# Conditioned top-2 mixture-of-experts layer with SiLU-gated experts and residual add

A Trainium2 kernel in raw Bass, and a series of changes to it. Each change is traced through the code, then its result is given.

Each token block is multiplied by conditioning matrices that the Pool queue gathers and the vector engine places as diagonal blocks in `arena`, while TensorE forms router logits and the vector engine picks the top two experts. The weights of the eight experts pass through stages, in `w_res` for the first seven and in `arena` for the last, where `squares`, `sum_lanes`, `scale_w`, `high` and `low` turn them into scaled fp16 high and low halves. Conditioned rows are split in the same way, stored to `x2s`, gathered per expert tile, run through gate, up, SiLU and down products, and added into `out` over a residual copy. `arena`, `w_res` and the row buffers are reused by several phases. The SP, Pool, scalar, TensorE and vector queues run independently and are ordered only by counted semaphore waits.

## The inputs

The reference program's inputs, by name, type and shape:

~~~text
x: float32 [64, 64, 512]
itok_B_1_198: int32 [64]
L0_cond_weights: float32 [200, 64, 64]
L0_ffn_gate_w: float32 [8, 512]
L0_ffn_gate_proj: float32 [8, 352, 512]
L0_ffn_up_proj: float32 [8, 352, 512]
L0_ffn_down_proj: float32 [8, 512, 352]
~~~

## The kernel

This version passes the check below. Parts that the changes do not touch are left out, as marked.

~~~python
from contextlib import ExitStack
import concourse.bass as bass
from concourse import mybir
P = 128
ALU = mybir.AluOpType
ACT = mybir.ActivationFunctionType
AX = mybir.AxisListType
F32 = mybir.dt.float32
BF16 = mybir.dt.bfloat16
F16 = mybir.dt.float16
I32 = mybir.dt.int32
TOPK = 2
GROUP = 4
XSLOTS = 4
BIG = 1.0e30
PRODUCTS = ((0, 0), (0, 1), (1, 0))
MANT = float(1 << 23)
N2_MIN = 67 * MANT
S_EXP = 205 * MANT
INV_EXP = 49 * MANT
def wait(eng, sem, count):
    if not isinstance(count, int) or count > 0:
        eng.wait_ge(sem, count)
def adaln_moe(nc, x, xT, cond, cond_w, gate_w, weights, F, out):
    N, T = x.shape
    C = cond_w.shape[1]
    E, W = weights.shape[0], weights.shape[2]
    KD = T // P
    NT = N // P
    NG = NT // GROUP
    FC = -(-F // P)
    FR = F - (FC - 1) * P
    TILES = TOPK * NT + E - 1
    META = T
    GU, DN = KD * 2 * F, FC * T
    ROW = T + 16
    assert 2 * C == P and KD * P == T and NG == E == 8 and FC == 3 and (TILES - 3) % XSLOTS == 0
    x2s = nc.dram_tensor("x2s", [N + P, ROW], F32, kind="Internal")
    with ExitStack() as ctx:
        def sb(name, shape, dt=F32):
            return ctx.enter_context(nc.sbuf_tensor(name, shape, dt))
        def sem(name):
            return ctx.enter_context(nc.semaphore(name))
        bank = [ctx.enter_context(nc.psum_tensor(f"bank{i}", [P, 512], F32)) for i in range(8)]
        before = sb("before", [P, P], BF16)
        ones = sb("ones", [P, P], BF16)
        ones_f = sb("ones_f", [P, NT * E])
        ident_h = sb("ident_h", [P, P], F16)
        lane = sb("lane", [P, 1])
        lane_pad = sb("lane_pad", [P, 1])
        rev_e = sb("rev_e", [P, NT, E])
        iota_e = sb("iota_e", [P, E])
        iota_r = sb("iota_r", [P, P], BF16)
        iota_q = sb("iota_q", [P, TILES + 1], BF16)
        iota_j = sb("iota_j", [P, TILES + 1])
        tile_m = sb("tile_m", [P, TOPK, NT])
        idx_lane = sb("idx_lane", [P, 1])
        cond_f = sb("cond_f", [P, NT])
        cond_i = sb("cond_i", [P, NT], I32)
        spare = sb("spare", [P, FC * P + F])
        zero_row = spare[:, 0:ROW]
        gw_sb = sb("gw_sb", [P, KD, E])
        w_res = sb("w_res", [P, E * W])
        w_16 = w_res[:, :].bitcast(F16)
        HN = NT // 2
        QW = TILES + 1
        A1 = max(NT * P, W)
        A2 = A1 + (HN * P + 3 * HN * QW) // 2
        A3 = A2 + 4 * NT * E
        arena = sb("arena", [P, max(A3 + 3 * NT * E, A1 + GROUP * P + W, A1 + 8 * T + QW * E)])
        w_last = arena[:, 0:W]
        XT_SLOTS = 4
        X0 = E * W - XT_SLOTS * GROUP * T
        def x_slot(g):
            return (g, 1) if g < 2 else (2 + g % 2, g // 2)
        w_pick = [arena[:, A1 + s * GROUP * C:A1 + (s + 1) * GROUP * C].rearrange("p (g c) -> p g c", c=C)
                  for s in range(2)]
        w_dump = arena[:, A1 + GROUP * P:A1 + GROUP * P + W]
        rows = [sb(f"rows{s}", [P, GROUP, ROW]) for s in range(2)]
        pick_idx = [sb(f"pick_idx{s}", [P, GROUP], I32) for s in range(2)]
        xT_in = [rows[s][:, :, :].rearrange("p g t -> p (g t)")[:, 0:KD * GROUP * P]
                 .rearrange("p (c n) -> p c n", c=KD) for s in range(2)]
        xg_sb = sb("xg_sb", [P, NT, E])
        n2_x = sb("n2_x", [P, GROUP])
        k_x = sb("k_x", [P, GROUP], I32)
        s_x = sb("s_x", [P, GROUP], I32)
        n2_w = sb("n2_w", [P, 2])
        k_w = sb("k_w", [P, 2], I32)
        s_w = [sb(f"s_w{s}", [P, 2], I32) for s in range(2)]
        inv_w = sb("inv_w", [P, 2, E], I32)
        inv_t = sb("inv_t", [P, 2, TILES + 1])
        lg, lg2, eq, cand = [arena[:, A2 + i * NT * E:A2 + (i + 1) * NT * E].rearrange("p (n e) -> p n e", e=E)
                             for i in range(4)]
        top = sb("top", [P, TOPK, NT])
        first = sb("first", [P, NT])
        gap = sb("gap", [P, NT])
        gap_e = sb("gap_e", [P, NT])
        den = sb("den", [P, NT])
        tw = sb("tw", [P, TOPK, NT])
        tw_all = sb("tw_all", [P, NT, E])
        hot = [sb(f"hot{k}", [P, NT, E]) for k in range(TOPK)]
        member = sb("member", [P, E, NT], BF16)
        tot, cum = arena[:, A3:A3 + E * NT], arena[:, A3 + E * NT:A3 + 2 * E * NT]
        slots = tot
        n_end = sb("n_end", [P, E])
# ... lines 106 to 110 left out
        off = sb("off", [P, E])
        prod = arena[:, A3 + 2 * E * NT:A3 + 3 * E * NT].rearrange("p (n e) -> p n e", e=E)
        entry = sb("entry", [P, TOPK * NT])
        entry_i = sb("entry_i", [P, TOPK * NT], I32)
# ... lines 115 to 118 left out
        ent_t = sb("ent_t", [P, TOPK * NT], BF16)
        one_hots = arena[:, A1:A2].bitcast(BF16)
        hot_r = one_hots[:, 0:HN * P].rearrange("p (n r) -> p n r", r=P)
        hot_q, val_t, val_p = [one_hots[:, HN * P + i * HN * QW:HN * P + (i + 1) * HN * QW]
                               .rearrange("p (n q) -> p n q", q=QW) for i in range(3)]
        list_f = sb("list_f", [P, QW])
        list_i = sb("list_i", [P, QW], I32)
        over = arena[:, A2:A2 + QW * E].rearrange("p (q e) -> p q e", e=E)
        picked = arena[:, A1 + 8 * T:A1 + 8 * T + QW * E].rearrange("p (q e) -> p q e", e=E)
        exp_f = sb("exp_f", [P, QW])
        exp_i = sb("exp_i", [P, QW], I32)
        exp_hot = sb("exp_hot", [P, QW, E], BF16)
        xg = [rows[0][:, s, :] for s in range(XSLOTS)]
        g_idx = [sb(f"g_idx{s}", [P, 1], I32) for s in range(XSLOTS)]
        s_idx = sb("s_idx", [P, 1], I32)
        xgT = [arena[:, A1 + s * T:A1 + (s + 1) * T].bitcast(F16).rearrange("p (v c n) -> p v c n", v=2, c=KD)
               for s in range(2)]
        sg = [arena[:, A1 + (2 + s) * T:A1 + (2 + s) * T + F] for s in range(2)]
        h = [arena[:, A1 + (4 + s) * T:A1 + (4 + s) * T + F] for s in range(2)]
        sq = arena[:, A1 + 6 * T:A1 + 6 * T + F]
        h_half = [arena[:, A1 + 7 * T:A1 + 8 * T].bitcast(F16)[:, 0:2 * F].rearrange("p (v f) -> p v f", v=2),
                  spare[:, FC * P:FC * P + F].bitcast(F16).rearrange("p (v f) -> p v f", v=2)]
        hT = [spare[:, 0:FC * P].bitcast(F16), rows[1][:, 2, 0:FC * P].bitcast(F16)]
# ... lines 142 to 150 left out
        X_BANKS = 6
# ... lines 152 to 154 left out
        ps_rank, ps_tot = bank[7][:, 0:E * NT], bank[7][:, E * NT:2 * E * NT]
        ps_list = bank[7][:, 0:2 * QW]
        ps_g, ps_u = bank[0:2], bank[2:4]
        ps_y = bank[4:6]
# ... lines 159 to 168 left out
        xT_ld = [sem(f"xT_ld{s}") for s in range(2)]
        x_ld = [sem(f"x_ld{s}") for s in range(XT_SLOTS)]
        pick_ld = [sem(f"pick_ld{s}") for s in range(2)]
        rows_st = [sem(f"rows_st{s}") for s in range(2)]
        x_st = sem("x_st")
        w_ld = [sem(f"w_ld{s}") for s in range(2)]
        w_sq = sem("w_sq")
        n2_ps = sem("n2_ps")
        w_scale = sem("w_scale")
# ... lines 178 to 183 left out
        xg_done = sem("xg_done")
        x2_ps = sem("x2_ps")
        x2_hi = sem("x2_hi")
        x2_lo = sem("x2_lo")
# ... lines 188 to 216 left out
        k_step = sem("k_step")
        inv_done = sem("inv_done")
        scy_done = sem("scy_done")
        y_done = sem("y_done")
        y_st = sem("y_st")
        POOL_CONSTS = 11
        block = ctx.enter_context(nc.Block())
        @block.sync
        def _(sp):
            sp.dma_start(gw_sb[:, :, :], gate_w).then_inc(gw_in, 16)
            def load_xT(g):
                wait(sp, xg_ps, g - 1)
                sp.dma_start(xT_in[g % 2], xT[:, g * GROUP * P:(g + 1) * GROUP * P]
                             .rearrange("(c p) n -> p c n", p=P)).then_inc(xT_ld[g % 2], 16)
            def load_x(g):
                slot, _ = x_slot(g)
                if g >= XT_SLOTS:
                    sp.wait_ge(x2_ps, (g - 1) * GROUP)
                at = X0 + slot * GROUP * T
                sp.dma_start(w_res[:, at:at + GROUP * T].rearrange("p (i t) -> p i t", t=T),
                             x[g * GROUP * P:(g + 1) * GROUP * P, :].rearrange("(i p) t -> p i t", p=P))\
                    .then_inc(x_ld[slot], 16)
            def load_w(e):
                stage = w_res[:, (e + 1) * W:(e + 2) * W] if e < E - 1 else w_last
                wait(sp, w_sq, e - 1)
                sp.dma_start(stage, weights[e]).then_inc(w_ld[e % 2], 16)
            def store(g):
                s = g % 2
                sp.wait_ge(x2_hi, (g + 1) * GROUP)
                sp.wait_ge(x2_lo, (g + 1) * GROUP)
                sp.wait_ge(meta_done, g + 1)
                sp.dma_start(x2s[bass.ds(g * GROUP * P, GROUP * P), :]
                             .rearrange("(i p) t -> p i t", p=P), rows[s][:, :, :]).then_inc(rows_st[s], 16)
            def residual(i):
                sp.dma_start(out[i * (N // 4):(i + 1) * (N // 4), :], x[i * (N // 4):(i + 1) * (N // 4), :])\
                    .then_inc(x_st, 16)
            load_xT(0)
            for g in range(1, NG):
                load_xT(g)
                if g < 6:
                    load_w(g - 1)
            for g in range(XT_SLOTS):
                load_x(g)
            load_x(4)
            load_w(5)
            store(0)
            load_x(5)
            store(1)
            load_x(6)
            store(2)
            residual(0)
            load_x(7)
            store(3)
            residual(1)
            store(4)
            residual(2)
            store(5)
            sp.wait_ge(x2_ps, NT)
            load_w(6)
            load_w(7)
            store(6)
            store(7)
            residual(3)
            sp.wait_ge(zeroed, 1)
            sp.dma_start(x2s[N:N + P, :], zero_row).then_inc(pads_out, 16)
            sp.dma_start(out[N:N + P, :], zero_row[:, 0:T]).then_inc(pads_out, 16)
        @block.gpsimd
        def _(pool):
            dmas = pool.alloc_register("dmas")
            pool.reg_mov(dmas, 0)
            def stand():
                pool.sem_inc(indexed, 1)
            pool.memset(ident_h[:, :], 0.0).then_inc(zeroed, 1)
            pool.memset(before[:, :], 1.0).then_inc(zeroed, 1)
            pool.memset(ones[:, :], 1.0).then_inc(consts, 1)
            pool.iota(lane[:, :], [[0, 1]], base=0, channel_multiplier=1,
                      allow_small_or_imprecise_dtypes=True).then_inc(consts, 1)
            pool.iota(lane_pad[:, :], [[0, 1]], base=N, channel_multiplier=1,
                      allow_small_or_imprecise_dtypes=True).then_inc(consts, 1)
            pool.iota(rev_e[:, :, :], [[0, NT], [-1, E]], base=E, channel_multiplier=0,
                      allow_small_or_imprecise_dtypes=True).then_inc(consts, 1)
            pool.iota(iota_e[:, :], [[1, E]], base=0, channel_multiplier=0,
                      allow_small_or_imprecise_dtypes=True).then_inc(consts, 1)
            pool.iota(iota_r[:, :], [[1, P]], base=0, channel_multiplier=0,
                      allow_small_or_imprecise_dtypes=True).then_inc(consts, 1)
            pool.iota(iota_q[:, :], [[1, QW]], base=0, channel_multiplier=0,
                      allow_small_or_imprecise_dtypes=True).then_inc(consts, 1)
            pool.iota(iota_j[:, :], [[1, QW]], base=0, channel_multiplier=0,
                      allow_small_or_imprecise_dtypes=True).then_inc(consts, 1)
            pool.iota(tile_m[:, :, :], [[0, TOPK], [1, NT]], base=-NT, channel_multiplier=0,
# ... lines 307 to 313 left out
            def pick(g, s, n):
                wait(pool, pick_ld[s], n * 16 * GROUP)
                wait(pool, diag_done, g - 1)
                pool.tensor_copy(pick_idx[s][:, :], cond_i[:, bass.ds(g * GROUP, GROUP)]).then_inc(idx_copied, 1)
                wait(pool, idx_copied, g + 1)
                stand()
                for i in range(GROUP):
                    pool.indirect_dma_start(
                        out=w_pick[s][:, i, :], out_offset=None, in_=cond_w,
                        in_offset=bass.IndirectOffsetOnAxis(ap=pick_idx[s][:, i:i + 1], axis=0),
                    ).then_inc(pick_ld[s], 16)
# ... lines 325 to 329 left out
            for half in range(2 * TOPK):
                pool.wait_ge(eq_done, half + 1)
                wait(pool, list_ps, half * 2 * HN)
                for val, ent in ((val_t, ent_t), (val_p, ent_v)):
                    ins = pool.tensor_tensor(val, hot_q, ent[:, half * HN:(half + 1) * HN].unsqueeze(2)
                                             .to_broadcast([P, HN, QW]), ALU.mult)
                ins.then_inc(hot_done, 1)
            pool.wait_ge(list_done, 1)
# ... lines 338 to 340 left out
            def gather(j, u, copies):
                pool.tensor_copy(g_idx[u][:, :], list_i[:, bass.ds(j, 1)]).then_inc(pool_idx, 1)
                pool.wait_ge(pool_idx, copies)
                stand()
                pool.indirect_dma_start(
                    out=xg[u], out_offset=None, in_=x2s[:, :],
                    in_offset=bass.IndirectOffsetOnAxis(ap=g_idx[u][:, :], axis=0)).then_inc(xg_ld[u], 16)
            def scatter(j, s, copies):
                wait(pool, y_st, 16 * j)
                pool.tensor_copy(s_idx[:, :], list_i[:, bass.ds(j, 1)]).then_inc(pool_idx, 1)
                pool.wait_ge(pool_idx, copies)
                pool.wait_ge(y_done, j + 1)
                stand()
                pool.indirect_dma_start(
                    out=out[:, :], out_offset=bass.IndirectOffsetOnAxis(ap=s_idx[:, :], axis=0),
                    in_=y[s], in_offset=None, compute_op=ALU.add).then_inc(y_st, 16)
            def step(j, u, more):
                scatter(j, u % 2, XSLOTS + 2 * j + 1)
                if more:
                    pool.wait_ge(xT_ps, j + 1)
                    pool.wait_ge(sc_done, j + 1)
                    pool.wait_ge(tw_done, j + 1)
                    gather(j + XSLOTS, u, XSLOTS + 2 * j + 2)
# ... lines 364 to 380 left out
        def _(act):
            with nc.allow_non_contiguous_dma(reason="ids of every other batch entry"):
                for b in range(2):
                    act.dma_start(cond_i[b * C:(b + 1) * C, :], cond[b:b + 1, :].to_broadcast([C, NT])).then_inc(cond_in, 16)
            def squares(e, s, n, stage, dump):
                act.wait_ge(w_ld[s], (n + 1) * 16)
                wait(act, w_scale, e)
                act.activation(dump[0], stage[0], ACT.Square, accum_out=n2_w[:, 0:1])
                act.activation(dump[1], stage[1], ACT.Square, accum_out=n2_w[:, 1:2]).then_inc(w_sq, 1)
            def exp(half):
                act.wait_ge(gap_done, half + 1)
                part = slice(half * HN, (half + 1) * HN)
                act.activation(gap_e[:, part], gap[:, part], ACT.Exp).then_inc(gap_exp, 1)
            def planes(e, v):
                at = e * (2 * W) + v * W
                return w_16[:, bass.ds(at, GU)], w_16[:, bass.ds(at + GU, DN)]
            def stage_of(e):
                return w_res[:, bass.ds((e + 1) * W, GU)], w_res[:, bass.ds((e + 1) * W + GU, DN)]
            def place_of(e):
                return w_res[:, bass.ds(e * W, GU)], w_res[:, bass.ds(e * W + GU, DN)]
            def high(e, s, stage):
                act.wait_ge(w_scale, e + 1)
                wait(act, w_lo, e)
                for m in range(2):
                    hi = act.activation(planes(e, 0)[m], stage[m], ACT.Copy, scale=s_w[s][:, m:m + 1].bitcast(F32))
                hi.then_inc(w_hi, 1)
            dump = w_dump[:, 0:GU], w_dump[:, GU:W]
            for g in range(NG):
                act.wait_ge(xg_ps, g + 1)
                act.activation(xg_sb[:, g * GROUP:(g + 1) * GROUP, :], ps_xg[g % 2], ACT.Copy).then_inc(xg_done, 1)
                if 3 <= g:
                    high(g - 3, (g - 3) % 2, stage_of(g - 3))
                if g == 6:
                    exp(0)
                if 2 <= g < 7:
                    squares(g - 2, g % 2, (g - 2) // 2, stage_of(g - 2), dump)
            def row_squares(g):
                s = g % 2
                wait(act, x_scale, g)
                wait(act, rows_st[s], g // 2 * 16)
                if g < 2:
                    act.wait_ge(xg_ps, NG)
                for i in range(GROUP):
                    t = g * GROUP + i
                    act.wait_ge(x2_ps, t + 1)
                    act.activation(rows[s][:, i, 0:T], ps_x2[t % X_BANKS][:, :], ACT.Square,
                                   accum_out=n2_x[:, i:i + 1]).then_inc(x_sq, 1)
            def row_high(g):
                act.wait_ge(x_scale, g + 1)
                for i in range(GROUP):
                    act.activation(rows[g % 2][:, i, 0:T // 2].bitcast(F16), ps_x2[(g * GROUP + i) % X_BANKS][:, :],
                                   ACT.Copy, scale=s_x[:, i:i + 1].bitcast(F32)).then_inc(x2_hi, 1)
            for g in range(NG):
                row_squares(g)
                if g == 0:
                    exp(1)
                row_high(g)
                if g == 4:
                    act.wait_ge(w_lo, 5)
                    squares(5, 1, 2, stage_of(5), place_of(5))
                if g == 5:
                    high(5, 1, stage_of(5))
            act.wait_ge(w_lo, E - 2)
            squares(E - 2, 0, E // 2 - 1, stage_of(E - 2), place_of(E - 2))
            high(E - 2, 0, stage_of(E - 2))
            last = w_last[:, 0:GU], w_last[:, GU:W]
            act.wait_ge(list_done, 1)
            squares(E - 1, 1, E // 2 - 1, last, dump)
            high(E - 1, 1, last)
            def evac_x(j, s):
                act.wait_ge(xT_ps, j + 1)
                act.activation(xgT[s], ps_xT, ACT.Copy).then_inc(xT_done, 1)
            def evac_h(j, s):
                act.wait_ge(hT_ps, j + 1)
                full = 2 * (FC - 1) * P
                act.activation(hT[s][:, 0:full], ps_hT[:, 0:full], ACT.Copy).then_inc(hT_done, 1)
                act.activation(hT[s][0:FR, full:full + 2 * P], ps_hT[0:FR, full:full + 2 * P],
                               ACT.Copy).then_inc(hT_done, 1)
            def hidden(j, s):
                wait(act, h_done, j - 1)
                act.wait_ge(sc_done, j + 1)
                act.wait_ge(gu_ps, j + 1)
                act.activation(sg[s], ps_g[s][:, 0:F], ACT.Silu, scale=sc_gu[s][:, 0:1]).then_inc(sg_done, 1)
                act.wait_ge(h_done, j + 1)
                act.activation(sq, h[s], ACT.Square, accum_out=n2_h[s][:, 0:1]).then_inc(h_sq, 1)
                act.wait_ge(h_scale, j + 1)
                act.activation(h_half[s][:, 0, :], h[s], ACT.Copy,
                               scale=s_h[s][:, 0:1].bitcast(F32)).then_inc(h_hi, 1)
            def step(j, u, last=False):
                s = u % 2
                if u:
                    wait(act, y_ps, j - 2)
                    evac_h(j - 1, 1 - s)
                if not last:
                    wait(act, gu_ps, j)
                    evac_x(j + 1, 1 - s)
                hidden(j, s)
# ... lines 478 to 488 left out
        def _(pe):
            pe.wait_ge(gw_in, 16)
            def sum_lanes(e):
                pe.wait_ge(w_sq, e + 1)
                wait(pe, w_scale, e)
                pe.matmul(ps_n2, ones_f[:, 0:P], n2_w[:, :], start=True, stop=True).then_inc(n2_ps, 1)
            def router(g):
                s = g % 2
                pe.wait_ge(xT_ld[s], (g // 2 + 1) * 16)
                wait(pe, xg_done, g - 1)
                for i in range(GROUP):
                    for c in range(KD):
                        mm = pe.matmul(ps_xg[s][:, i, :], xT_in[s][:, c, i * P:(i + 1) * P], gw_sb[:, c, :],
                                       start=(c == 0), stop=(c == KD - 1))
                mm.then_inc(xg_ps, 1)
            def logits(g):
                pe.wait_ge(xg_done, g + 1)
                pe.wait_ge(diag_done, g + 1)
                half, first_tile = g // (NG // 2), g % (NG // 2) * GROUP
                for i in range(GROUP):
                    t = g * GROUP + i
                    mm = pe.matmul(ps_lg[half][:, first_tile + i, :], arena[:, t * P:(t + 1) * P], xg_sb[:, t, :],
                                   start=True, stop=True)
                mm.then_inc(lg_ps, 1)
            for g in range(NG):
                router(g)
                if g > 0:
                    logits(g - 1)
                if 2 <= g < 7:
                    sum_lanes(g - 2)
            logits(NG - 1)
            def condition(g):
                slot, loads = x_slot(g)
                pe.wait_ge(x_ld[slot], loads * 16)
                for i in range(GROUP):
                    t = g * GROUP + i
                    at = X0 + (slot * GROUP + i) * T
                    wait(pe, x2_hi, t - X_BANKS + 1)
                    wait(pe, x2_lo, t - X_BANKS + 1)
                    pe.matmul(ps_x2[t % X_BANKS][:, :], arena[:, t * P:(t + 1) * P], w_res[:, at:at + T],
                              start=True, stop=True).then_inc(x2_ps, 1)
            pe.wait_ge(xg_done, NG)
            condition(0)
            pe.wait_ge(routed, 2)
            mem = member[:, :, :].rearrange("p e n -> p (e n)")
            pe.matmul(ps_rank, before[:, :], mem, start=True, stop=True)
            pe.matmul(ps_tot, ones[:, :], mem, start=True, stop=True).then_inc(ranks_ps, 1)
            def list_half(half):
                pe.wait_ge(hot_done, half + 1)
                for t in range(HN):
                    for v, val in enumerate((val_p, val_t)):
                        pe.matmul(ps_list[:, v * QW:(v + 1) * QW], hot_r[:, t, :], val[:, t, :],
                                  start=(half == 0 and t == 0 and v == 0),
                                  stop=(half == 3 and t == HN - 1), skip_group_check=True).then_inc(list_ps, 1)
            for g in range(1, NG):
# ... lines 544 to 546 left out
                if g == 5:
                    sum_lanes(5)
            list_half(3)
            sum_lanes(E - 2)
            sum_lanes(E - 1)
            pe.wait_ge(list_done, 1)
            def transpose_x(j, u, n):
                pe.wait_ge(xg_ld[u % XSLOTS], 16 * (n + 1))
                wait(pe, xT_done, j)
                halves = xg[u % XSLOTS][:, 0:T].bitcast(F16)
                for v in range(2):
                    for c in range(KD):
                        tr = pe.transpose(ps_xT[:, v, c, :], halves[:, v * T + c * P:v * T + (c + 1) * P], ident_h[:, :])
                tr.then_inc(xT_ps, 1)
            def gate_up(j, s, at, chunks):
                if 0 in chunks:
                    pe.wait_ge(xT_done, j + 1)
                    wait(pe, h_done, j - 1)
                for c in chunks:
                    for n, (vx, vw) in enumerate(PRODUCTS):
                        for b, ps in ((0, ps_g), (1, ps_u)):
                            mm = pe.matmul(ps[s][:, 0:F], xgT[s][:, vx, c, :],
                                           w_16[:, bass.ds(at + vw * W + (2 * c + b) * F, F)],
                                           start=(c == 0 and n == 0), stop=(c == KD - 1 and n == len(PRODUCTS) - 1))
                if KD - 1 in chunks:
                    mm.then_inc(gu_ps, 1)
            def transpose_h(j, s):
                pe.wait_ge(h_hi, j + 1)
                pe.wait_ge(h_lo, j + 1)
                wait(pe, hT_done, 2 * j)
                for c in range(FC):
                    w = P if c < FC - 1 else FR
                    for v in range(2):
                        tr = pe.transpose(ps_hT[0:w, (2 * c + v) * P:(2 * c + v + 1) * P],
                                          h_half[s][:, v, c * P:c * P + w], ident_h[:, :])
                tr.then_inc(hT_ps, 1)
            def down(j, s, at):
                pe.wait_ge(hT_done, 2 * (j + 1))
                wait(pe, y_done, j - 1)
                for c in range(FC):
                    w = P if c < FC - 1 else FR
                    for n, (vh, vw) in enumerate(PRODUCTS):
                        mm = pe.matmul(ps_y[s][:, :], hT[s][0:w, (2 * c + vh) * P:(2 * c + vh + 1) * P],
                                       w_16[0:w, bass.ds(at + vw * W + GU + c * T, T)],
                                       start=(c == 0 and n == 0), stop=(c == FC - 1 and n == len(PRODUCTS) - 1))
                mm.then_inc(y_ps, 1)
            def weights_of(j):
                return pe.value_load(exp_i[0:1, bass.ds(j, 1)], min_val=0, max_val=E - 1) * (2 * W)
            def step(j, u, n_next, last=False):
                s = u % 2
                at = weights_of(j)
                gate_up(j, s, at, range(0, KD - 1))
                if u:
                    transpose_h(j - 1, 1 - s)
                if not last:
                    transpose_x(j + 1, u + 1, n_next)
                gate_up(j, s, at, range(KD - 1, KD))
                if u:
                    down(j - 1, 1 - s, weights_of(j - 1))
# ... lines 606 to 619 left out
        def _(dve):
            done = [0]
            def link(ins, base=0):
                done[0] += 1
                ins.then_inc(rt, 1)
                dve.wait_ge(rt, base + done[0])
# ... lines 626 to 632 left out
            dve.tensor_scalar(cond_i[:, :], cond_f[:, :], float(C), idx_lane[:, 0:1], ALU.mult,
                              ALU.add).then_inc(idx_ready, 2)
            link(dve.memset(arena[:, 0:NT * P], 0.0))
            def scale(n2_bits, k, s_bits, inv_bits, lk):
                lk(dve.tensor_scalar(k, n2_bits, N2_MIN, MANT, ALU.max, ALU.add))
                lk(dve.tensor_scalar(k, k, 24, None, ALU.logical_shift_right))
                lk(dve.tensor_scalar(s_bits, k, -MANT, S_EXP, ALU.mult, ALU.add))
                lk(dve.tensor_scalar(inv_bits, k, MANT, INV_EXP, ALU.mult, ALU.add))
            def scale_w(e, s):
                lk = link
                dve.wait_ge(n2_ps, e + 1)
                wait(dve, w_lo, e - 1)
                scale(ps_n2.bitcast(I32), k_w[:, :], s_w[s][:, :], inv_w[:, :, bass.ds(e, 1)].rearrange("p m e -> p (m e)"), lk)
                dve.sem_inc(w_scale, 1)
            def low(e, s, stage, parts=(0, 1)):
                dve.wait_ge(w_hi, e + 1)
                for m in parts:
                    lo, w = ((0, GU), (GU, DN))[m]
                    at = e * (2 * W) + lo
                    ins = dve.scalar_tensor_tensor(out=w_16[:, bass.ds(at + W, w)], in0=stage[m],
                                                   scalar=s_w[s][:, m:m + 1].bitcast(F32), in1=w_16[:, bass.ds(at, w)],
                                                   op0=ALU.mult, op1=ALU.subtract)
                if 1 in parts:
                    ins.then_inc(w_lo, 1)
            def stage_of(e):
                return w_res[:, bass.ds((e + 1) * W, GU)], w_res[:, bass.ds((e + 1) * W + GU, DN)]
            def diagonal(g, s, n):
                dve.wait_ge(pick_ld[s], (n + 1) * 16 * GROUP)
                for b in range(2):
                    c = slice(b * C, (b + 1) * C)
                    blocks = arena[c, bass.ds(g * GROUP * P, GROUP * P)].rearrange("p (i n) -> p i n", n=P)[:, :, c]
                    copy = dve.tensor_copy(blocks, w_pick[s][c, :, :])
                copy.then_inc(diag_done, 1)
            def spread(a):
                return a.unsqueeze(2).to_broadcast([P, HN, E])
            def top_two(half):
                part = slice(half * HN, (half + 1) * HN)
                dve.wait_ge(lg_ps, (half + 1) * NG // 2)
                link(dve.tensor_copy(lg[:, part, :], ps_lg[half]))
                src = lg
                for k in range(TOPK):
                    link(dve.tensor_reduce(top[:, k, part], src[:, part, :], AX.X, ALU.max))
                    link(dve.tensor_tensor(eq[:, part, :], src[:, part, :], spread(top[:, k, part]), ALU.is_equal))
                    link(dve.tensor_tensor(cand[:, part, :], eq[:, part, :], rev_e[:, part, :], ALU.mult))
                    link(dve.tensor_reduce(first[:, part], cand[:, part, :], AX.X, ALU.max))
                    link(dve.tensor_tensor(hot[k][:, part, :], rev_e[:, part, :], spread(first[:, part]), ALU.is_equal))
                    if k == 0:
                        link(dve.scalar_tensor_tensor(out=lg2[:, part, :], in0=hot[k][:, part, :], scalar=-BIG,
                                                      in1=lg[:, part, :], op0=ALU.mult, op1=ALU.add))
                        src = lg2
                dve.tensor_tensor(gap[:, part], top[:, 1, part], top[:, 0, part], ALU.subtract).then_inc(gap_done, 1)
                dve.tensor_tensor(member[:, :, part].rearrange("p e n -> p n e"), hot[0][:, part, :], hot[1][:, part, :],
                                  ALU.add).then_inc(routed, 1)
            def softmax(half):
                part = slice(half * HN, (half + 1) * HN)
                dve.wait_ge(gap_exp, half + 1)
                link(dve.tensor_scalar(den[:, part], gap_e[:, part], 1.0, None, ALU.add))
                link(dve.reciprocal(tw[:, 0, part], den[:, part]))
                link(dve.tensor_tensor(tw[:, 1, part], gap_e[:, part], tw[:, 0, part], ALU.mult))
                link(dve.tensor_tensor(eq[:, part, :], hot[0][:, part, :], spread(tw[:, 0, part]), ALU.mult))
                link(dve.tensor_tensor(cand[:, part, :], hot[1][:, part, :], spread(tw[:, 1, part]), ALU.mult))
                link(dve.tensor_tensor(tw_all[:, part, :], eq[:, part, :], cand[:, part, :], ALU.add))
            for g in range(NG):
                if 3 <= g:
                    low(g - 3, (g - 3) % 2, stage_of(g - 3))
                diagonal(g, g % 2, g // 2)
                if 2 <= g < 7:
                    scale_w(g - 2, g % 2)
                if g == 5:
                    top_two(0)
                if g == 7:
                    softmax(0)
            dve.wait_ge(xg_ps, NG)
            for s in range(2):
                link(dve.memset(rows[s][:, :, META + E + 1:ROW], 0.0))
            top_two(1)
            def row_scale(g):
                s = g % 2
                dve.wait_ge(x_sq, (g + 1) * GROUP)
                wait(dve, rows_st[s], g // 2 * 16)
                wait(dve, x2_lo, g * GROUP)
                scale(n2_x[:, :].bitcast(I32), k_x[:, :], s_x[:, :], rows[s][:, :, META + E].bitcast(I32), link)
                dve.sem_inc(x_scale, 1)
                dve.tensor_copy(rows[s][:, :, META:META + E],
                                tw_all[:, g * GROUP:(g + 1) * GROUP, :]).then_inc(meta_done, 1)
            def row_low(g):
                for i in range(GROUP):
                    t = g * GROUP + i
                    dve.wait_ge(x2_hi, t + 1)
                    dve.scalar_tensor_tensor(out=rows[g % 2][:, i, T // 2:T].bitcast(F16), in0=ps_x2[t % X_BANKS][:, :],
                                             scalar=s_x[:, i:i + 1].bitcast(F32),
                                             in1=rows[g % 2][:, i, 0:T // 2].bitcast(F16),
                                             op0=ALU.mult, op1=ALU.subtract).then_inc(x2_lo, 1)
# ... lines 726 to 758 left out
            def one_hot(half):
                wait(dve, hot_done, half)
                wait(dve, list_ps, half * 2 * HN)
                for out_m, iota, ent, w in ((hot_q, iota_q, ent_q, QW), (hot_r, iota_r, ent_r, P)):
                    eq_ins = dve.tensor_tensor(out_m, iota[:, :].unsqueeze(1).to_broadcast([P, HN, w]),
                                               ent[:, half * HN:(half + 1) * HN].unsqueeze(2)
                                               .to_broadcast([P, HN, w]), ALU.is_equal)
                eq_ins.then_inc(eq_done, 1)
            one_hot(0)
            row_low(0)
            link(dve.tensor_tensor(over, iota_j[:, :].unsqueeze(2).to_broadcast([P, QW, E]),
                                   t_end[:, :].unsqueeze(1).to_broadcast([P, QW, E]), ALU.is_ge))
            link(dve.tensor_reduce(exp_f[:, :], over, AX.X, ALU.add))
            link(dve.tensor_scalar(exp_f[:, :], exp_f[:, :], float(E - 1), None, ALU.min))
            link(dve.tensor_copy(exp_i[:, :], exp_f[:, :]))
            link(dve.tensor_tensor(exp_hot[:, :, :], iota_e[:, :].unsqueeze(1).to_broadcast([P, QW, E]),
                                   exp_f[:, :].unsqueeze(2).to_broadcast([P, QW, E]), ALU.is_equal))
            for g in range(1, NG):
                row_scale(g)
# ... lines 778 to 780 left out
                if g == 5:
                    scale_w(5, 1)
                if g == 6:
                    low(5, 1, stage_of(5))
            dve.wait_ge(list_ps, 2 * TOPK * NT)
            link(dve.tensor_scalar(list_f[:, :], ps_list[:, 0:QW], lane_pad[:, 0:1], None, ALU.add))
            link(dve.scalar_tensor_tensor(out=list_f[:, :], in0=ps_list[:, QW:2 * QW], scalar=float(P),
                                          in1=list_f[:, :], op0=ALU.mult, op1=ALU.add))
            link(dve.tensor_copy(list_i[:, :], list_f[:, :]))
            dve.sem_inc(list_done, 1)
            scale_w(E - 2, 0)
            low(E - 2, 0, stage_of(E - 2))
            scale_w(E - 1, 1)
            low(E - 1, 1, (w_last[:, 0:GU], w_last[:, GU:W]))
            for m in range(2):
                link(dve.tensor_tensor(picked, exp_hot[:, :, :],
                                       inv_w[:, m, :].bitcast(F32).unsqueeze(1).to_broadcast([P, QW, E]), ALU.mult))
                link(dve.tensor_reduce(inv_t[:, m, :], picked, AX.X, ALU.add))
            def weight(j, u, n):
                dve.wait_ge(xg_ld[u], 16 * (n + 1))
                wait(dve, tw_done, j)
                wait(dve, scy_done, j - 3)
                dve.tensor_tensor(tmp_e[:, :], xg[u][:, META:META + E],
                                  exp_hot[:, bass.ds(j, 1), :].rearrange("p a e -> p (a e)"), ALU.mult).then_inc(tw_step, 1)
                wait(dve, h_done, j - 1)
                wait(dve, sg_done, j - 1)
                dve.tensor_tensor(sc_gu[u % 2][:, :], xg[u][:, META + E:META + E + 1],
                                  inv_t[:, 0, bass.ds(j, 1)], ALU.mult).then_inc(sc_done, 1)
                dve.wait_ge(tw_step, j + 1)
                dve.tensor_reduce(tw_t[u][:, :], tmp_e[:, :], AX.X, ALU.add).then_inc(tw_done, 1)
            def hidden(j, u):
# ... lines 812 to 819 left out
                wait(dve, inv_done, j)
                dve.tensor_scalar(k_h[:, :], n2_h[s][:, :].bitcast(I32), N2_MIN, MANT, ALU.max,
                                  ALU.add).then_inc(k_step, 1)
                dve.wait_ge(k_step, 2 * j + 1)
# ... lines 824 to 837 left out
            def scaled(j, u):
                s = u % 2
                dve.wait_ge(y_ps, j + 1)
                dve.wait_ge(scy_done, j + 1)
                wait(dve, y_st, 16 * (j - 1))
                dve.tensor_scalar(y[s], ps_y[s][:, :], sc_y[s][:, 0:1], None, ALU.mult).then_inc(y_done, 1)
            def step(j, u, n):
                weight(j, u, n)
                hidden(j, u)
                if not (isinstance(j, int) and j == 0):
                    scaled(j - 1, (u - 1) % XSLOTS)
# ... lines 849 to 854 left out
def kernel(x, itok_B_1_198, L0_cond_weights, L0_ffn_gate_w, L0_ffn_gate_proj, L0_ffn_up_proj, L0_ffn_down_proj):
# ... lines 856 to 858 left out
    B, C, T = x.shape
    E, F, _ = L0_ffn_gate_proj.shape
    N = B * C
    flat = np.ascontiguousarray(x).reshape(N, T)
    def chunked(w):
        return np.transpose(np.asarray(w).reshape(E, F, T // 128, 128), (0, 3, 2, 1))
    gate_up = np.stack([chunked(L0_ffn_gate_proj), chunked(L0_ffn_up_proj)], axis=3).reshape(E, 128, -1)
    FC = -(-F // 128)
# ... lines 867 to 878 left out
    args = [nc.dram_tensor(name, a.shape, mybir.dt.from_np(a.dtype), kind="ExternalInput").ap()
            for name, a in arrays.items()]
    out = nc.dram_tensor("out", (N + 128, T), F32, kind="ExternalOutput").ap()
# ... lines 882 to 885 left out
~~~

## The check

Each version is built for the chip and then run in the instruction-level simulator with its race detector on. The run must end, and the outputs must be finite and agree with the reference within bounds. A version can fail by a data race (a PSUM bank conflict among them), a semaphore race, a deadlock, NaN or inf, wrong values, a read of memory that it has not written, or a refusal by the build. The simulator fills memory that was never written with NaN and refuses most reads of bytes that still belong to an earlier tile.

## Change 1, to the kernel above

~~~diff
--- before.py
+++ after.py
@@ -237,6 +237,8 @@
                              x[g * GROUP * P:(g + 1) * GROUP * P, :].rearrange("(i p) t -> p i t", p=P))\
                     .then_inc(x_ld[slot], 16)
             def load_w(e):
+                if e == 5:
+                    sp.wait_ge(x2_ps, 2 * GROUP)
                 stage = w_res[:, (e + 1) * W:(e + 2) * W] if e < E - 1 else w_last
                 wait(sp, w_sq, e - 1)
                 sp.dma_start(stage, weights[e]).then_inc(w_ld[e % 2], 16)
@@ -257,25 +259,20 @@
                     load_w(g - 1)
             for g in range(XT_SLOTS):
                 load_x(g)
-            load_x(4)
+            store(0)
             load_w(5)
-            store(0)
-            load_x(5)
             store(1)
-            load_x(6)
-            store(2)
-            residual(0)
-            load_x(7)
-            store(3)
-            residual(1)
-            store(4)
-            residual(2)
-            store(5)
+            for g in range(2, 6):
+                load_x(g + 2)
+                store(g)
+                if g in (3, 5):
+                    residual(g // 4)
             sp.wait_ge(x2_ps, NT)
             load_w(6)
             load_w(7)
             store(6)
             store(7)
+            residual(2)
             residual(3)
             sp.wait_ge(zeroed, 1)
             sp.dma_start(x2s[N:N + P, :], zero_row).then_inc(pads_out, 16)
@@ -511,11 +508,11 @@
                                    start=True, stop=True)
                 mm.then_inc(lg_ps, 1)
             for g in range(NG):
+                if g >= 3:
+                    sum_lanes(g - 3)
                 router(g)
                 if g > 0:
                     logits(g - 1)
-                if 2 <= g < 7:
-                    sum_lanes(g - 2)
             logits(NG - 1)
             def condition(g):
                 slot, loads = x_slot(g)
@@ -693,11 +690,10 @@
                 link(dve.tensor_tensor(cand[:, part, :], hot[1][:, part, :], spread(tw[:, 1, part]), ALU.mult))
                 link(dve.tensor_tensor(tw_all[:, part, :], eq[:, part, :], cand[:, part, :], ALU.add))
             for g in range(NG):
-                if 3 <= g:
+                diagonal(g, g % 2, g // 2)
+                if g >= 3:
+                    scale_w(g - 3, (g - 3) % 2)
                     low(g - 3, (g - 3) % 2, stage_of(g - 3))
-                diagonal(g, g % 2, g // 2)
-                if 2 <= g < 7:
-                    scale_w(g - 2, g % 2)
                 if g == 5:
                     top_two(0)
                 if g == 7:
~~~

The change moves sum_lanes and scale_w one iteration later on their queues, puts each diagonal first, and reorders the SP queue's loads, stores and residuals, with an x2_ps wait in load_w(5). Two things are to be checked: whether load_w(5) overwrites only x slots that condition has finished reading, and whether squares(3)'s writes to w_dump are ordered against top_two(0)'s use of lg, lg2, eq and cand.

`stage_of(5)` is `w_res[:, 6 * W:7 * W]` and overlaps x slots 0 and 1, which hold groups 0 and 1. `condition` raises `x2_ps` once per tile, and matmuls complete in program order, so `sp.wait_ge(x2_ps, 2 * GROUP)`, a count of 8, stands for both groups read. The kernel above issues `load_w(5)` just after `load_x(4)` refills slot 2, so its layout keeps that stage clear of slots 2 and 3. This place holds.

With T = 512, `A2` is A1 + 2752, and `lg` to `cand` span A1 + 2752 to A1 + 3776. `w_dump` runs from A1 + 512 for W = 8F + 1536 columns, at least 3592 because `FC == 3`, and covers them all.

At g = 5 the vector queue runs, after `diagonal(5)`, which awaits only picks, `scale_w(2)`, `low(2)`, `top_two(0)`. Their waits are `n2_ps` 3, hence `squares(2)`; `w_hi` 3, hence `high(2)`; `lg_ps` 4, hence `xg_done` 4. `squares(3)` stands behind `high(2)` and needs only its own load and `w_scale` 3. Nothing orders its write against `link(dve.tensor_copy(lg[:, part, :], ps_lg[half]))`, so the logits can be overwritten.

Verdict: it fails with a data race.

Result: the version failed with a data race.

~~~text
RaceCondition: Single-core race (core 0)
WRITE(arena) without proper synchronization with prior op WRITE(arena) which is Activation instruction #21, but this WRITE is only synchronized with Activation instructions through #20.
Prior Instruction I-639 : ACT Activation wait:S[w_scale]>=3 out=[dt.float32@arena_set+4864:[[9216, 128], [1, 2816]], dt.float32@n2_w_set:[[2, 128], [1, 1]]] in=[dt.float32@w_res_set+17408:[[34816, 128], [1, 2816]], 0, 1, 0] func=ActivationFunctionType.Square 
Current Instruction I-3853 : DVE TensorCopy wait:S[lg_ps]>=4 out=[dt.float32@arena_set+7104:[[9216, 128], [1, 128]]] in=[dt.float32@bank4_set:[[512, 128], [1, 128]]]  update:S[rt]++1
~~~

## Change 2, to the kernel above

~~~diff
--- before.py
+++ after.py
@@ -73,9 +73,10 @@
         X0 = E * W - XT_SLOTS * GROUP * T
         def x_slot(g):
             return (g, 1) if g < 2 else (2 + g % 2, g // 2)
+        dump = (w_res[:, X0 + 2 * GROUP * T:X0 + 2 * GROUP * T + GU],
+                arena[:, A1 + GROUP * P:A1 + GROUP * P + DN])
         w_pick = [arena[:, A1 + s * GROUP * C:A1 + (s + 1) * GROUP * C].rearrange("p (g c) -> p g c", c=C)
                   for s in range(2)]
-        w_dump = arena[:, A1 + GROUP * P:A1 + GROUP * P + W]
         rows = [sb(f"rows{s}", [P, GROUP, ROW]) for s in range(2)]
         pick_idx = [sb(f"pick_idx{s}", [P, GROUP], I32) for s in range(2)]
         xT_in = [rows[s][:, :, :].rearrange("p g t -> p (g t)")[:, 0:KD * GROUP * P]
@@ -237,6 +238,8 @@
                              x[g * GROUP * P:(g + 1) * GROUP * P, :].rearrange("(i p) t -> p i t", p=P))\
                     .then_inc(x_ld[slot], 16)
             def load_w(e):
+                if e == 5:
+                    sp.wait_ge(x2_ps, 2 * GROUP)
                 stage = w_res[:, (e + 1) * W:(e + 2) * W] if e < E - 1 else w_last
                 wait(sp, w_sq, e - 1)
                 sp.dma_start(stage, weights[e]).then_inc(w_ld[e % 2], 16)
@@ -255,27 +258,25 @@
                 load_xT(g)
                 if g < 6:
                     load_w(g - 1)
-            for g in range(XT_SLOTS):
-                load_x(g)
-            load_x(4)
+            load_x(0)
+            load_x(1)
+            sp.wait_ge(w_sq, 5)
+            load_x(2)
+            load_x(3)
+            store(0)
             load_w(5)
-            store(0)
-            load_x(5)
             store(1)
-            load_x(6)
-            store(2)
-            residual(0)
-            load_x(7)
-            store(3)
-            residual(1)
-            store(4)
-            residual(2)
-            store(5)
+            for g in range(2, 6):
+                load_x(g + 2)
+                store(g)
+                if g in (3, 5):
+                    residual(g // 4)
             sp.wait_ge(x2_ps, NT)
             load_w(6)
             load_w(7)
             store(6)
             store(7)
+            residual(2)
             residual(3)
             sp.wait_ge(zeroed, 1)
             sp.dma_start(x2s[N:N + P, :], zero_row).then_inc(pads_out, 16)
@@ -404,7 +405,6 @@
                 for m in range(2):
                     hi = act.activation(planes(e, 0)[m], stage[m], ACT.Copy, scale=s_w[s][:, m:m + 1].bitcast(F32))
                 hi.then_inc(w_hi, 1)
-            dump = w_dump[:, 0:GU], w_dump[:, GU:W]
             for g in range(NG):
                 act.wait_ge(xg_ps, g + 1)
                 act.activation(xg_sb[:, g * GROUP:(g + 1) * GROUP, :], ps_xg[g % 2], ACT.Copy).then_inc(xg_done, 1)
@@ -445,7 +445,7 @@
             high(E - 2, 0, stage_of(E - 2))
             last = w_last[:, 0:GU], w_last[:, GU:W]
             act.wait_ge(list_done, 1)
-            squares(E - 1, 1, E // 2 - 1, last, dump)
+            squares(E - 1, 1, E // 2 - 1, last, (arena[:, A1:A1 + GU], arena[:, A1 + GU:A1 + W]))
             high(E - 1, 1, last)
             def evac_x(j, s):
                 act.wait_ge(xT_ps, j + 1)
@@ -511,11 +511,11 @@
                                    start=True, stop=True)
                 mm.then_inc(lg_ps, 1)
             for g in range(NG):
+                if g >= 3:
+                    sum_lanes(g - 3)
                 router(g)
                 if g > 0:
                     logits(g - 1)
-                if 2 <= g < 7:
-                    sum_lanes(g - 2)
             logits(NG - 1)
             def condition(g):
                 slot, loads = x_slot(g)
@@ -693,11 +693,10 @@
                 link(dve.tensor_tensor(cand[:, part, :], hot[1][:, part, :], spread(tw[:, 1, part]), ALU.mult))
                 link(dve.tensor_tensor(tw_all[:, part, :], eq[:, part, :], cand[:, part, :], ALU.add))
             for g in range(NG):
-                if 3 <= g:
+                diagonal(g, g % 2, g // 2)
+                if g >= 3:
+                    scale_w(g - 3, (g - 3) % 2)
                     low(g - 3, (g - 3) % 2, stage_of(g - 3))
-                diagonal(g, g % 2, g // 2)
-                if 2 <= g < 7:
-                    scale_w(g - 2, g % 2)
                 if g == 5:
                     top_two(0)
                 if g == 7:
~~~

The change splits the squares dump between x slots 2 and 3 of w_res and a shorter arena range, gives the last squares its own range, and reorders the SP, PE and DVE queues. Two things are to be checked: whether load_x(2) and load_x(3) follow every dump write into their slots, and whether squares(3)'s arena writes cannot collide with top_two(0)'s use of lg, lg2, eq and cand.

The `w_res` half of `dump` starts at slot 2 and is GU = 8F columns, at most 3072 of the 4096 in slots 2 and 3. Only `squares(0)` to `squares(4)` receive `dump`; later calls write `place_of` ranges or `arena[:, A1:A1 + W]`. Each call raises `w_sq` once, on the second of its two activations, and ScalarE takes its queue in strict FIFO order. `sp.wait_ge(w_sq, 5)` stands before `load_x(2)` and `load_x(3)`, so all five dumps are finished. `squares(4)` needs `load_w(4)`, the xT loads, and `exp(0)` behind `top_two(0)`; SP has issued all those loads already, so the wait can be met.

The arena half runs from A1 + 512 for DN = 3 * 512 columns and ends at A1 + 2048. `A2` is A1 + (16 * 128 + 3 * 16 * 72) // 2 = A1 + 2752, where `lg` begins, followed by `lg2`, `eq` and `cand`. The later `scale_w` leaves `squares(3)` free to run beside `top_two(0)`, but 704 columns separate their arena ranges, and `top_two` touches no column of `w_res`.

Verdict: it passes the check.

Result: the version passed the check.

## Change 3, on top of change 2

~~~diff
--- before.py
+++ after.py
@@ -67,7 +67,7 @@
         A1 = max(NT * P, W)
         A2 = A1 + (HN * P + 3 * HN * QW) // 2
         A3 = A2 + 4 * NT * E
-        arena = sb("arena", [P, max(A3 + 3 * NT * E, A1 + GROUP * P + W, A1 + 8 * T + QW * E)])
+        arena = sb("arena", [P, max(A3 + 3 * NT * E, A1 + 8 * T + QW * E)])
         w_last = arena[:, 0:W]
         XT_SLOTS = 4
         X0 = E * W - XT_SLOTS * GROUP * T
~~~

The change drops the term A1 + GROUP * P + W from the width of arena and leaves every view and instruction as it was. Two things are to be checked: whether the last squares' output range arena[:, A1:A1 + W] ends inside the new width, and whether the arena half of dump, from A1 + GROUP * P over DN columns, ends inside it too.

A full bank of 512 columns, `ps_y[s][:, :]`, receives T columns, so T = 512; NT is 32 and `QW` is 72. `A2` is A1 + 2752 and `A3` is A1 + 3776. The two remaining terms are `A3 + 3 * NT * E` = A1 + 4544 and `A1 + 8 * T + QW * E` = A1 + 4672, so the width is A1 + 4672. The last `squares` writes `arena[:, A1:A1 + W]`. `W` is GU + DN = 8F + 1536, and `FC == 3` bounds F by 384, so `W` is at most 4608. The range ends at least 64 columns inside the width.

The arena half of `dump` starts at A1 + `GROUP * P` = A1 + 512 and has DN = 3 * 512 = 1536 columns. It ends at A1 + 2048.

The other views end inside too: `w_last` at W, which `A1` is never below, `prod` at A1 + 4544, and `picked` exactly at A1 + 4672. The dropped term measured `w_dump`, a view that the version it starts from does not have. No wait or instruction moves.

Verdict: it passes the check.

Result: the version passed the check.

## Change 4, to the kernel above

~~~diff
--- before.py
+++ after.py
@@ -693,11 +693,10 @@
                 link(dve.tensor_tensor(cand[:, part, :], hot[1][:, part, :], spread(tw[:, 1, part]), ALU.mult))
                 link(dve.tensor_tensor(tw_all[:, part, :], eq[:, part, :], cand[:, part, :], ALU.add))
             for g in range(NG):
-                if 3 <= g:
+                diagonal(g, g % 2, g // 2)
+                if g >= 3:
+                    scale_w(g - 3, (g - 3) % 2)
                     low(g - 3, (g - 3) % 2, stage_of(g - 3))
-                diagonal(g, g % 2, g // 2)
-                if 2 <= g < 7:
-                    scale_w(g - 2, g % 2)
                 if g == 5:
                     top_two(0)
                 if g == 7:
~~~

The change puts diagonal(g) first in the vector engine's routing loop and moves scale_w one iteration later, directly before low of the same expert. Two things are to be checked: whether the waits on n2_ps, w_scale, w_sq and diag_done can all be met without a cycle, and whether squares(3)'s writes to w_dump are ordered against top_two(0)'s use of lg, lg2, eq and cand.

`scale_w(e)` now stands at g = e + 3 and waits for `n2_ps` e + 1. That comes from `sum_lanes(e)`, which TensorE issues at g = e + 2 behind `router(e + 2)`. `sum_lanes(e)` needs `w_sq` e + 1 and `w_scale` e, that is `squares(e)`, released by `router(e + 2)`, and `scale_w(e - 1)` one vector iteration earlier. `diagonal(g)` waits only for picks, and `logits(g)` waits for its `diag_done`. Every wait points backwards, so no cycle forms.

`lg`, `lg2`, `eq` and `cand` span A1 + 2752 to A1 + 3776. `w_dump` begins at A1 + 512 and is at least 3592 columns long, so it contains them. At g = 5 the calls before `top_two(0)` are `diagonal(5)`, `scale_w(2)` and `low(2)`. They await `pick_ld`, `n2_ps` 3 and `w_hi` 3, which reach the scalar queue no further than `high(2)`. `dve.wait_ge(lg_ps, (half + 1) * NG // 2)` adds only `xg_done` 4 from that queue.

`squares(3)` comes right after `high(2)` and is released by `w_scale` 3. Its write to `w_dump` and the copy of the logits into `lg` are unordered, and either can destroy the other.

Verdict: it fails with a data race.

Result: the version failed with a data race.

~~~text
RaceCondition: Single-core race (core 0)
WRITE(arena) without proper synchronization with prior op WRITE(arena) which is Activation instruction #21, but this WRITE is only synchronized with Activation instructions through #20.
Prior Instruction I-638 : ACT Activation wait:S[w_scale]>=3 out=[dt.float32@arena_set+4864:[[9216, 128], [1, 2816]], dt.float32@n2_w_set:[[2, 128], [1, 1]]] in=[dt.float32@w_res_set+17408:[[34816, 128], [1, 2816]], 0, 1, 0] func=ActivationFunctionType.Square 
Current Instruction I-3852 : DVE TensorCopy wait:S[lg_ps]>=4 out=[dt.float32@arena_set+7104:[[9216, 128], [1, 128]]] in=[dt.float32@bank4_set:[[512, 128], [1, 128]]]  update:S[rt]++1
~~~
